# A change to a kernel

A Trainium2 kernel in raw Bass. Each change is traced through the code before it is run; then its result is given, and at the end why.

## The inputs

The reference program's inputs, by name, type and shape:

~~~text
x: float32 [8, 256, 1024]
itok_B_0_2: int32 [8]
itok_B_0_23: int32 [8]
L0_cond_W: float32 [1024, 1024]
L0_cond_lora_A: float32 [5, 1024, 32]
L0_cond_lora_B_w: float32 [1024, 32]
L1_cond_W: float32 [1024, 1024]
L1_cond_b: float32 [1024]
L1_cond_lora_As: float32 [32, 1024, 16]
L1_cond_lora_Bs: float32 [32, 16, 1024]
~~~

## The kernel

This version passes the check below. Parts that the changes do not touch are left out, as marked.

~~~python
from contextlib import ExitStack
import concourse.bass as bass
from concourse import mybir
F32 = mybir.dt.float32
F32R = mybir.dt.float32r
I32 = mybir.dt.int32
ALU = mybir.AluOpType
COPY = mybir.ActivationFunctionType.Copy
P = 128
LORA0_SCALE = 16 / 32
LORA1_SCALE = 32 / 16
def two_layer_lora_kernel(nc, x, label0, slot1, w0, a0, b0w, w1, bias, a1, b1, out):
    B, S, D = x.shape
    NL, _, R0 = a0.shape
    NS, _, R1 = a1.shape
    KT = D // P
    CH = S
    G1 = B * R1
    H = D // 2
    HK = KT // 2
    GR = P // 32
    UB = 48
    assert (S, D, R0, R1, B) == (256, 1024, 32, 16, 8)
    base = (nc.sbuf_base + 31) // 32 * 32
    SLOT = HK * H * 4
    EYE = 23 * SLOT
    INDEX = EYE + P * 4
    B0A1 = INDEX + 256
    U = B0A1 + 1024
    P_HI = U + 3 * S * 4
    P_LO = P_HI + D * 4
# ... lines 32 to 34 left out
    CT = B0_RAW + 12 * R0 * 4
    C = CT + 3 * H * 4
    def at(name, shape, dt, offset):
        size = 4
        for n in shape[1:]:
            size *= n
        assert base + offset + size <= nc.sbuf_usable_end, name
        return nc.alloc_sbuf_tensor_at(name, shape, dt, offset=base + offset)
    def big(name, slot, dt=F32R):
        return at(name, [P, HK, H], dt, slot * SLOT)
    a11, a11_hi, a11_lo = big("a11", 0, F32), big("a11_hi", 1), big("a11_lo", 2)
    b11, b11_hi, b11_lo = big("b11", 3, F32), big("b11_hi", 4), big("b11_lo", 5)
# ... lines 47 to 50 left out
    a21 = big("a21", 14, F32)
# ... lines 52 to 55 left out
    t1, t1_lo, t1_hi = big("t1", 3, F32), big("t1_lo", 3), big("t1_hi", 1)
    t2, t2_lo, t2_hi = big("t2", 7, F32), big("t2_lo", 9), big("t2_hi", 8)
    t3, t3_lo, t3_hi = big("t3", 13, F32), big("t3_lo", 13), big("t3_hi", 10)
    t4, t4_lo, t4_hi = big("t4", 12, F32), big("t4_lo", 12), big("t4_hi", 7)
    s1, s1_lo, s1_hi = big("s1", 14, F32), big("s1_lo", 14), big("s1_hi", 2)
    s2, s2_lo, s2_hi = big("s2", 0, F32), big("s2_lo", 17), big("s2_hi", 16)
    s3, s3_lo, s3_hi = big("s3", 12, F32), big("s3_lo", 12), big("s3_hi", 11)
    s4, s4_lo, s4_hi = big("s4", 6, F32), big("s4_lo", 6), big("s4_hi", 0)
    m1, m17, ym = big("m1", 19, F32), big("m17", 22, F32), big("ym", 9, F32)
# ... lines 65 to 72 left out
    xt = at("xt", [P, 4, HK, P], F32, 10 * SLOT)
    lhs_hi = at("lhs_hi", [P, KT, CH], F32R, 21 * SLOT)
    lhs_lo = at("lhs_lo", [P, KT, CH], F32R, 6 * SLOT)
    s_sum = at("s_sum", [P, 4, HK, P], F32, 8 * SLOT)
# ... lines 77 to 97 left out
    c_hi = at("c_hi", [P, KT, G1], F32R, C)
    c_lo = at("c_lo", [P, KT, G1], F32R, C + KT * G1 * 4)
# ... lines 100 to 110 left out
    with ExitStack() as ctx:
        bank = [ctx.enter_context(nc.psum_tensor(f"bank{n}", [P, 512], F32)) for n in range(8)]
        def sem(name):
            return ctx.enter_context(nc.semaphore(name))
# ... lines 115 to 122 left out
        a21_in = [sem(f"a21_in{j}") for j in range(2)]
# ... lines 124 to 127 left out
        zeroed = sem("zeroed")
# ... lines 129 to 132 left out
        b0a1_done, b0a1_part_made, b0a1_all_made = sem("b0a1_done"), sem("b0a1_part_made"), sem("b0a1_all_made")
        ct_done, ct_made, ct_turned = sem("ct_done"), sem("ct_made"), sem("ct_turned")
        c_hi_made, c_lo_made = sem("c_hi_made"), sem("c_lo_made")
        n_eyed, w0_eyed, turned = sem("n_eyed"), sem("w0_eyed"), sem("turned")
        w1_made, w1_hi_made, w1_lo_made = sem("w1_made"), sem("w1_hi_made"), sem("w1_lo_made")
        w0_hi_made, w0_lo_made = sem("w0_hi_made"), sem("w0_lo_made")
        t_hi_made, t_lo_made = sem("t_hi_made"), sem("t_lo_made")
        T3_AT, T2_AT, T1_AT, T4_AT = 0, 2, 4, 6
        vs_hi_made, vs_lo_made = sem("vs_hi_made"), sem("vs_lo_made")
        S3_AT, S2_AT, S4_AT, S1_AT = 0, 2, 4, 6
        v_done = sem("v_done")
        M1, M7, M6, M2, M3, M5, M4 = range(0, 7 * HK, HK)
        s1_made, s2_made = sem("s1_made"), sem("s2_made")
        s3_made, s4_made = sem("s3_made"), sem("s4_made")
        t1_made, t2_made, t3_made, t4_made = sem("t1_made"), sem("t2_made"), sem("t3_made"), sem("t4_made")
        vm1_made, vm17_made, vy_made = sem("vm1_made"), sem("vm17_made"), sem("vy_made")
# ... lines 149 to 155 left out
        xt_made, s_sum_made = sem("xt_made"), sem("s_sum_made")
# ... lines 157 to 169 left out
        BANK_A, BANK_B, BANK_C, BANK_D, BANK_E, U_BANK = bank[:6]
        LOW = bank[0:4]
        HIGH = [bank[5], bank[4], bank[7], bank[6]]
        TURN_BANK = [bank[6], bank[7], bank[4]]
        Q_BANK = [bank[5], bank[6]]
        C_BANK = [bank[4], bank[5]]
        B0A1_BANK = bank[7]
        CT_BANK = [bank[4], bank[7]]
        C11, C12, C21, C22 = range(4)
        halves = [slice(0, H), slice(H, D)]
        PAIR = [slice(0, 2), slice(2, 4)]
        def quarter(t, g):
            return t[:, HK * (g % 2):HK * (g % 2) + HK, P * (g // 2):P * (g // 2) + P]
        @block.sync
        def _(sp):
            w0_v = w0.rearrange("(b j p) (a i) -> p b j a i", b=2, p=P, a=2)
            w1_v = w1.rearrange("(n t p) (b j k) -> p n t b j k", n=2, p=P, b=2, k=P)
            def load_a(tile, a, b, j, there):
                sp.dma_start(tile[:, j, :], w0_v[:, b, j, a, :]).then_inc(there, 16)
            def load_n(tile, n, b, j, there):
                sp.dma_start(tile[:, j, :, :], w1_v[:, n, :, b, j, :]).then_inc(there, 16)
# ... lines 191 to 196 left out
            sp.dma_start(b0_raw[:, 0:KT, :], b0w.rearrange("(t p) r -> p t r", p=P)).then_inc(b0_in, 16)
            for j in range(HK):
                load_n(n22, 1, 1, j, n22_in[j // 2])
            for j in range(HK):
                load_n(n12, 1, 0, j, n12_in[j // 2])
            for j in range(HK):
                load_a(a21, 1, 0, j, a21_in[j // 2])
            for j in range(HK):
                load_a(a22, 1, 1, j, a22_in[j // 2])
            for j in range(HK):
# ... lines 207 to 214 left out
            def load_x(b):
                for g in range(GR):
                    src = x[bass.DynSlice(b, 1), :, :].rearrange("o (sl sb) (t i) -> sl (o sb t) i", sl=32, i=P)
                    sp.dma_start(raw[32 * g:32 * g + 32, :].rearrange("p (st r) -> p st r", r=32),
                                 src[:, :, 32 * g:32 * g + 32]).then_inc(x_in, 16)
            def load_a0(b):
                lab = sp.value_load(index_ok[0:1, bass.DynSlice(b, 1)], min_val=0, max_val=NL - 1)
                src = a0[bass.DynSlice(lab, 1), :, :].rearrange("o (t p) k -> p (o t) k", p=P)
                sp.dma_start(a0_raw[:, :, :], src).then_inc(a0_in, 16)
            def load_b1(b):
                which = sp.value_load(index_ok[0:1, bass.DynSlice(b + B, 1)], min_val=0, max_val=NS - 1)
                src = b1[bass.DynSlice(which, 1), :, :].rearrange("o r n -> (o r) n")
                sp.dma_start(b1_raw[96:96 + R1, :], src).then_inc(b1_in, 16)
# ... lines 228 to 236 left out
            def store(b, n):
                sp.wait_ge(c_made[n], b + 1)
                dst = out[bass.DynSlice(b, 1), :, H * (n % 2):H * (n % 2) + H].rearrange(
                    "o (p odd) i -> odd (o p) i", odd=2)
                sp.dma_start(dst[n // 2], y[:, n, :]).then_inc(y_out[n], 16)
            def next_adapters(b):
                sp.wait_ge(ac_a0l_made, b + 1)
                load_a0(b + 1)
                sp.wait_ge(b1_lo_made, b + 1)
                load_b1(b + 1)
            def next_x(b):
                sp.wait_ge(xt_made, 4 * b + 8)
                load_x(b + 2)
            def batch(b):
                next_adapters(b)
                next_x(b)
                for n in (C11, C22, C12, C21):
                    store(b, n)
# ... lines 255 to 265 left out
        def _(pool):
            def tt(out_ap, one, other, op, made):
                nc.gpsimd.tensor_tensor(out_ap, one, other, op).then_inc(made, 1)
# ... lines 269 to 273 left out
            def add_eye_n(tile, j, made):
                tt(tile[:, j, j, :], tile[:, j, j, :], eye[:, :], ALU.add, made)
            def add_eye_a(tile, j, made):
                part = tile[:, j, P * j:P * j + P]
                tt(part, part, eye[:, :], ALU.add, made)
# ... lines 279 to 303 left out
            pool.wait_ge(zeroed, 5)
            nc.gpsimd.memset(b1_raw[96:128, :], 0.0).then_inc(zeroed, 1)
            pool.wait_ge(zeroed, 6)
            def adapter_columns(b):
                cols = bass.DynSlice(b * R1, R1)
                nc.gpsimd.tensor_copy(ac[:, :, R0:UB], c_hi[:, :, cols].bitcast(F32)).then_inc(ac_c_made, 1)
                nc.gpsimd.tensor_copy(ac[:, :, 64 + R0:64 + UB], c_lo[:, :, cols].bitcast(F32)).then_inc(ac_c_made, 1)
            def b0a1_columns(b):
                nc.gpsimd.tensor_copy(b0a1[:, :], b0a1_all[:, bass.DynSlice(b * R1, R1)]).then_inc(ac_c_made, 1)
            def sums(b):
                def total(j, one, other, op):
                    nc.gpsimd.tensor_tensor(s_sum[:, j, :, :], one, other, op).then_inc(s_sum_made, 1)
                pool.wait_ge(xt_made, 4 * b + 4)
                total(0, xt[:, 2, :, :], xt[:, 3, :, :], ALU.add)
                pool.wait_ge(s_sum_made, 4 * b + 1)
                total(1, s_sum[:, 0, :, :], xt[:, 0, :, :], ALU.subtract)
                total(2, xt[:, 0, :, :], xt[:, 2, :, :], ALU.subtract)
                pool.wait_ge(s_sum_made, 4 * b + 2)
                total(3, xt[:, 1, :, :], s_sum[:, 1, :, :], ALU.subtract)
            pool.wait_ge(v_done, M3 + HK)
            sums(0)
            pool.wait_ge(c_lo_made, 2)
            adapter_columns(0)
            pool.wait_ge(b0a1_all_made, 1)
            b0a1_columns(0)
            def batch(b):
                pool.wait_ge(u_done, b + 1)
                adapter_columns(b + 1)
                pool.wait_ge(corr_done, b + 1)
                b0a1_columns(b + 1)
                for j in range(4):
                    pool.wait_ge(s_lo_made[j], b + 1)
                sums(b + 1)
            batch(0)
# ... lines 338 to 340 left out
        def _(act):
            def copy(out_ap, in_ap, made, scale=1.0):
                nc.scalar.activation(out_ap, in_ap, COPY, scale=scale).then_inc(made, 1)
            def high(tile, of, part, made):
                copy(tile[:, part, :], of[:, part, :], made)
            def bank_copy(tile, m, ps, made):
                copy(tile[:, m, :], ps[:, :], made)
            for j in range(HK):
# ... lines 349 to 352 left out
                high(a11_hi, a11, j, w0_hi_made)
                act.wait_ge(w1_lo_made, j + 1)
                bank_copy(b11, j, TURN_BANK[j % 3], w1_made)
                if j == 2:
                    act.wait_ge(b0_in, 16)
                    act.wait_ge(zeroed, 1)
                    act.wait_ge(b0s_made, 1)
                    copy(b0_st[:, :, 0:R0], b0_raw[:, :, :], b0_hi_made)
            for j in range(HK):
                act.wait_ge(turned, HK + j + 1)
                bank_copy(b22, j, TURN_BANK[(HK + j) % 3], w1_made)
            for m in range(HK):
                act.wait_ge(v_done, M1 + m + 1)
                bank_copy(m1, m, LOW[m], vm1_made)
            for h in range(2):
                act.wait_ge(t3_made, 2 * h + 2)
                high(t3_hi, t3, PAIR[h], t_hi_made)
                act.wait_ge(s3_made, h + 1)
                high(s3_hi, s3, PAIR[h], vs_hi_made)
            def s2_t2_high(h):
                act.wait_ge(t2_made, h + 1)
                high(t2_hi, t2, PAIR[h], t_hi_made)
                act.wait_ge(s2_made, h + 1)
                high(s2_hi, s2, PAIR[h], vs_hi_made)
            act.wait_ge(turned, 2 * HK)
            s2_t2_high(0)
            for m in range(HK):
                act.wait_ge(v_done, M7 + m + 1)
                bank_copy(m17, m, LOW[m], vm17_made)
            s2_t2_high(1)
            act.wait_ge(a1_in, 16 * B)
            copy(a1_hi[:, :, :], a1_raw[:, :, :, :].rearrange("p t b r -> p t (b r)"), a1_hi_made, LORA1_SCALE)
            for j in range(HK):
                act.wait_ge(turned, 3 * HK + j + 1)
                bank_copy(b21_hi, j, TURN_BANK[j % 3], w1_hi_made)
                act.wait_ge(w1_lo_made, HK + j + 1)
                bank_copy(b21, j, TURN_BANK[j % 3], w1_made)
            act.wait_ge(v_done, M6 + HK)
            for j in range(HK):
                act.wait_ge(a12_in[j], 16)
                high(a12_hi, a12, j, w0_hi_made)
            for m in range(HK):
                bank_copy(ym, m, LOW[m], vy_made)
            def q_half(h):
                act.wait_ge(q_done, h + 1)
                copy(q_part[:, :], Q_BANK[h][64:96, :], q_part_made, LORA0_SCALE)
            def p_high(h):
                act.wait_ge(q_made, h + 1)
                copy(p_hi[0:R0, halves[h]], q[:, :], p_q_made)
                copy(p_hi[64:64 + R0, halves[h]], q[:, :], p_q_made)
# ... lines 403 to 408 left out
            act.wait_ge(a1_lo_made, 1)
            act.wait_ge(ct_done, 1)
            copy(ct[:, 0:H], C_BANK[0][:, :], ct_made)
            act.wait_ge(b0a1_done, 1)
            copy(q_part[:, 0:G1], B0A1_BANK[64:96, 0:G1], b0a1_part_made, LORA0_SCALE)
            act.wait_ge(b0a1_all_made, 1)
            q_half(1)
            p_high(1)
            act.wait_ge(vs_lo_made, S2_AT + 2)
            for h in range(2):
                act.wait_ge(s4_made, h + 1)
                high(s4_hi, s4, PAIR[h], vs_hi_made)
            for h in range(2):
                high(s1_hi, s1, PAIR[h], vs_hi_made)
            for h in range(2):
                act.wait_ge(w0_eyed, HK + 2 * h + 2)
                high(a22_hi, a22, PAIR[h], w0_hi_made)
            for m in range(HK):
                act.wait_ge(v11_made, m + 1)
                copy(v11_hi[:, m, :], v11[:, m, :], v11_hi_made)
            for h in range(2):
                high(t1_hi, t1, PAIR[h], t_hi_made)
            act.wait_ge(t_lo_made, T2_AT + 2)
            for h in range(2):
                act.wait_ge(t4_made, h + 1)
                high(t4_hi, t4, PAIR[h], t_hi_made)
            def a0_high(b):
                act.wait_ge(a0_in, 16 * b + 16)
                copy(ac[:, :, 0:R0], a0_raw[:, :, :], ac_a0h_made)
            def b1_high(b):
                act.wait_ge(b1_in, 16 * b + 16)
                copy(p_hi[32:64, :], b1_raw[96:128, :], b1_hi_made)
                copy(p_hi[96:128, :], b1_raw[96:128, :], b1_hi_made)
            def a_high(b, g):
                act.wait_ge(xt_made, 4 * b + g + 1)
                copy(quarter(lhs_hi, g), xt[:, g, :, :], a_hi_made[g])
            def s_high(b, j):
                act.wait_ge(s_sum_made, 4 * b + j + 1)
                copy(s_hi[:, j, :, :], s_sum[:, j, :, :], s_hi_made[j])
            def vt23_high(m):
                act.wait_ge(vt2_made, m + 1)
                copy(vt2_hi[:, m, :], vt2[:, m, :], vt2_hi_made)
                act.wait_ge(vt3_made, m + 1)
                copy(vt3_hi[:, m, :], vt3[:, m, :], vt3_hi_made)
# ... lines 453 to 520 left out
        def _(dve):
            def tt(out_ap, one, other, op, made):
                nc.vector.tensor_tensor(out_ap, one, other, op).then_inc(made, 1)
            def low(tile, of, hi, part, made):
                tt(tile[:, part, :], of[:, part, :], hi[:, part, :].bitcast(F32), ALU.subtract, made)
# ... lines 526 to 540 left out
            for j in range(HK):
                dve.wait_ge(w1_hi_made, j + 1)
                tt(b11_lo[:, j, :], TURN_BANK[j % 3][:, :], b11_hi[:, j, :].bitcast(F32), ALU.subtract, w1_lo_made)
                dve.wait_ge(w0_hi_made, j + 1)
# ... lines 545 to 550 left out
            dve.wait_ge(b0s_made, 1)
            dve.wait_ge(b0_hi_made, 1)
            tt(b0_st[:, :, 64:64 + R0], b0_raw[:, :, :], b0_st[:, :, 0:R0].bitcast(F32), ALU.subtract, b0_lo_made)
            def t1_t3(j):
                dve.wait_ge(turned, 2 * HK + j + 1)
                dve.wait_ge(w1_made, HK + j + 1)
                tt(t1[:, j, :], TURN_BANK[(2 * HK + j) % 3][:, :], b11[:, j, :], ALU.subtract, t1_made)
                tt(t3[:, j, :], TURN_BANK[(2 * HK + j) % 3][:, :], b22[:, j, :], ALU.subtract, t3_made)
            def t3_low(h):
                dve.wait_ge(t_hi_made, T3_AT + h + 1)
                low(t3_lo, t3, t3_hi, PAIR[h], t_lo_made)
            def s3_low(h):
                dve.wait_ge(vs_hi_made, S3_AT + h + 1)
                low(s3_lo, s3, s3_hi, PAIR[h], vs_lo_made)
            def v11_low(m):
                dve.wait_ge(v11_hi_made, m + 1)
                low(v11_lo, v11, v11_hi, m, v11_lo_made)
            def q_half(h):
                dve.wait_ge(q_part_made, h + 1)
                if h:
                    dve.wait_ge(p_q_made, 2)
                nc.vector.scalar_tensor_tensor(out=q[:, :], in0=Q_BANK[h][0:R0, :], scalar=LORA0_SCALE,
                                               in1=q_part[:, :], op0=ALU.mult, op1=ALU.add).then_inc(q_made, 1)
            def p_low(h):
                dve.wait_ge(p_q_made, 2 * h + 2)
                tt(p_lo[0:R0, halves[h]], q[:, :], p_hi[0:R0, halves[h]].bitcast(F32), ALU.subtract, p_ql_made)
            def s3_sum(h):
                dve.wait_ge(turned, 2 * h + 2)
                dve.wait_ge(w0_eyed, HK)
                dve.wait_ge(a21_in[h], 32)
                tt(s3[:, PAIR[h], :], a21[:, PAIR[h], :], a11[:, PAIR[h], :], ALU.subtract, s3_made)
            def s1_sum(h):
                dve.wait_ge(w0_eyed, HK + 2 * h + 2)
                dve.wait_ge(s3_made, h + 1)
                tt(s1[:, PAIR[h], :], a21[:, PAIR[h], :], a22[:, PAIR[h], :], ALU.add, s1_made)
            def t2_sum(h):
                dve.wait_ge(t1_made, 2 * h + 2)
                tt(t2[:, PAIR[h], :], b22[:, PAIR[h], :], t1[:, PAIR[h], :], ALU.subtract, t2_made)
            def s2_sum(h):
                dve.wait_ge(s1_made, h + 1)
                tt(s2[:, PAIR[h], :], s1[:, PAIR[h], :], a11[:, PAIR[h], :], ALU.subtract, s2_made)
            def t2_low(h):
                dve.wait_ge(t_hi_made, T2_AT + h + 1)
                low(t2_lo, t2, t2_hi, PAIR[h], t_lo_made)
            def s2_low(h):
                dve.wait_ge(vs_hi_made, S2_AT + h + 1)
                low(s2_lo, s2, s2_hi, PAIR[h], vs_lo_made)
            def s1_low(h):
                dve.wait_ge(vs_hi_made, S1_AT + h + 1)
                dve.wait_ge(s2_made, h + 1)
                low(s1_lo, s1, s1_hi, PAIR[h], vs_lo_made)
            def a22_low(h):
                dve.wait_ge(w0_hi_made, 2 * HK + h + 1)
                dve.wait_ge(s1_made, h + 1)
                low(a22_lo, a22, a22_hi, PAIR[h], w0_lo_made)
            def b22_low(h):
                dve.wait_ge(w1_hi_made, 2 * HK + h + 1)
                dve.wait_ge(t2_made, h + 1)
                low(b22_lo, b22, b22_hi, PAIR[h], w1_lo_made)
            def s4_sum(h):
                dve.wait_ge(s2_made, h + 1)
                tt(s4[:, PAIR[h], :], s2[:, PAIR[h], :], a12[:, PAIR[h], :], ALU.subtract, s4_made)
            def t4_sum(h):
                dve.wait_ge(t2_made, h + 1)
                dve.wait_ge(w1_made, 2 * HK + 2 * h + 2)
                tt(t4[:, PAIR[h], :], b21[:, PAIR[h], :], t2[:, PAIR[h], :], ALU.subtract, t4_made)
            t1_t3(0)
            t1_t3(1)
            s3_sum(0)
            t1_t3(2)
            t3_low(0)
            s3_low(0)
            t1_t3(3)
            s3_sum(1)
            t3_low(1)
            s3_low(1)
            for h in range(2):
                s1_sum(h)
                s2_sum(h)
                t2_sum(h)
                t2_low(h)
                s2_low(h)
            raw_a1 = a1_raw[:, :, :, :].rearrange("p t b r -> p t (b r)")
            dve.wait_ge(a1_hi_made, 1)
            nc.vector.scalar_tensor_tensor(out=a1_lo[:, :, :], in0=raw_a1, scalar=LORA1_SCALE,
                                           in1=a1_hi[:, :, :].bitcast(F32), op0=ALU.mult,
                                           op1=ALU.subtract).then_inc(a1_lo_made, 1)
            tt(a1d[:, :, :], raw_a1[:, HK:KT, :], raw_a1[:, 0:HK, :], ALU.subtract, a1d_made)
            for j in range(HK):
                dve.wait_ge(w1_hi_made, HK + j + 1)
                tt(b21_lo[:, j, :], TURN_BANK[j % 3][:, :], b21_hi[:, j, :].bitcast(F32), ALU.subtract, w1_lo_made)
            for j in range(HK):
                dve.wait_ge(w0_hi_made, HK + j + 1)
                low(a12_lo, a12, a12_hi, j, w0_lo_made)
            q_half(0)
            b22_low(0)
            b22_low(1)
            dve.wait_ge(a1d_made, 1)
            dve.wait_ge(a1_hi_made, 2)
            nc.vector.scalar_tensor_tensor(out=a1d_lo[:, :, :], in0=a1d[:, :, :], scalar=LORA1_SCALE,
                                           in1=a1d_hi[:, :, :].bitcast(F32), op0=ALU.mult,
                                           op1=ALU.subtract).then_inc(a1_lo_made, 1)
            p_low(0)
            s4_sum(0)
            s4_sum(1)
            t4_sum(0)
            t4_sum(1)
            dve.wait_ge(b0a1_part_made, 1)
            nc.vector.scalar_tensor_tensor(out=b0a1_all[:, :], in0=B0A1_BANK[0:R0, 0:G1], scalar=LORA0_SCALE,
                                           in1=q_part[:, 0:G1], op0=ALU.mult, op1=ALU.add).then_inc(b0a1_all_made, 1)
            q_half(1)
            p_low(1)
            for h in range(2):
                dve.wait_ge(vs_hi_made, S4_AT + h + 1)
                low(s4_lo, s4, s4_hi, PAIR[h], vs_lo_made)
            def v11_sum(m):
                dve.wait_ge(v_done, M2 + m + 1)
                dve.wait_ge(vm1_made, m + 1)
                tt(v11[:, m, :], HIGH[m][:, :], m1[:, m, :], ALU.add, v11_made)
            v11_sum(0)
            v11_sum(1)
            s1_low(0)
            v11_sum(2)
            s1_low(1)
            v11_sum(3)
            for h in range(2):
                a22_low(h)
            for m in range(HK):
                v11_low(m)
            for h in range(2):
                dve.wait_ge(t_hi_made, T1_AT + h + 1)
                low(t1_lo, t1, t1_hi, PAIR[h], t_lo_made)
            def turn_x(b, quarters):
                dve.wait_ge(x_in, 64 * b + 64)
                rows = raw[:, :].rearrange("p (sb odd h e r) -> p odd h sb e r", sb=GR, odd=2, h=2, e=HK)
                for n in quarters:
                    nc.vector.transpose(xt[:, n, :, :].rearrange("p e (s sb) -> p sb e s", sb=GR).bitcast(I32),
                                        rows[:, n // 2, n % 2].bitcast(I32)).then_inc(xt_made, 1)
            def vt23(m):
                dve.wait_ge(v_done, M3 + m + 1)
                dve.wait_ge(vm17_made, m + 1)
                tt(vt2[:, m, :], HIGH[m][:, :], m17[:, m, :], ALU.add, vt2_made)
                dve.wait_ge(vt2_made, m + 1)
                dve.wait_ge(v11_lo_made, m + 1)
                tt(vt3[:, m, :], vt2[:, m, :], v11[:, m, :], ALU.subtract, vt3_made)
            def vt23_low(m):
                dve.wait_ge(vt2_hi_made, m + 1)
                low(vt2_lo, vt2, vt2_hi, m, vt2_lo_made)
                dve.wait_ge(vt3_hi_made, m + 1)
                dve.wait_ge(vt3_made, m + 1)
                low(vt3_lo, vt3, vt3_hi, m, vt3_lo_made)
            vt23(0)
            vt23(1)
            for h in range(2):
                dve.wait_ge(t_hi_made, T4_AT + h + 1)
                low(t4_lo, t4, t4_hi, PAIR[h], t_lo_made)
            vt23(2)
            dve.wait_ge(q_done, 2)
            turn_x(0, range(1))
            vt23(3)
            turn_x(0, range(1, 4))
            for m in range(HK):
                vt23_low(m)
            for h in range(2):
                dve.wait_ge(c_hi_made, h + 1)
                tt(c_lo[:, HK * h:HK * h + HK, :], CT_BANK[h][:, :].rearrange("p (t n) -> p t n", t=HK),
                   c_hi[:, HK * h:HK * h + HK, :].bitcast(F32), ALU.subtract, c_lo_made)
            def a0_low(b):
                dve.wait_ge(ac_a0h_made, b + 1)
                tt(ac[:, :, 64:64 + R0], a0_raw[:, :, :], ac[:, :, 0:R0].bitcast(F32), ALU.subtract, ac_a0l_made)
            def b1_low(b):
                dve.wait_ge(b1_hi_made, 2 * b + 2)
                tt(p_lo[32:64, :], b1_raw[96:128, :], p_hi[96:128, :].bitcast(F32), ALU.subtract, b1_lo_made)
            def a_low(b, g):
                dve.wait_ge(a_hi_made[g], b + 1)
                tt(quarter(lhs_lo, g), xt[:, g, :, :], quarter(lhs_hi, g).bitcast(F32), ALU.subtract, a_lo_made[g])
            def s_low(b, j):
                dve.wait_ge(s_hi_made[j], b + 1)
                tt(s_lo[:, j, :, :], s_sum[:, j, :, :], s_hi[:, j, :, :].bitcast(F32), ALU.subtract, s_lo_made[j])
            def turn_next(b, quarters):
                for g in quarters:
                    dve.wait_ge(a_lo_made[g], b)
                    turn_x(b, (g,))
            def u_total(b):
                dve.wait_ge(u_part_made, b + 1)
                tt(u_sum[:, :], U_BANK[0:64, 0:S], u_part[:, :], ALU.add, u_sum_made)
            def h_and_low(b):
                dve.wait_ge(corr_done, b + 1)
                tt(u_sum[32:UB, :], BANK_E[32:UB, 0:S], u_sum[32:UB, :], ALU.add, h_made)
                dve.wait_ge(u_hi_made, b + 1)
                tt(u_st[64:64 + UB, :], u_sum[0:UB, :], u_st[0:UB, :].bitcast(F32), ALU.subtract, u_lo_made)
            a0_low(0)
            for g in range(4):
                a_low(0, g)
            for j in range(4):
                s_low(0, j)
            b1_low(0)
            def v22_vt1(m):
                dve.wait_ge(v22_hi_made, m + 1)
                tt(v22_lo[:, m, :], LOW[m][:, :], v22_hi[:, m, :].bitcast(F32), ALU.subtract, v22_lo_made)
                tt(vt1[:, m, :], LOW[m][:, :], vt2[:, m, :], ALU.subtract, vt1_made)
            def v21_vt4(m):
                dve.wait_ge(v_done, M4 + m + 1)
                dve.wait_ge(vy_made, m + 1)
                tt(v21[:, m, :], HIGH[m][:, :], ym[:, m, :], ALU.add, v21_made)
                dve.wait_ge(v21_made, m + 1)
                tt(vt4[:, m, :], v21[:, m, :], vt2[:, m, :], ALU.subtract, vt4_made)
# ... lines 758 to 773 left out
            def batch(b, first, final):
# ... lines 775 to 779 left out
                if not first:
                    dve.wait_ge(c_made[C21], b)
                tt(u2_sum[:, :], BANK_B[:, :], m1_sum[:, :], ALU.add, u2_made)
                if not final:
                    dve.wait_ge(s_sum_made, 4 * b + 4)
                    turn_next(b + 1, range(2))
                if first:
                    dve.wait_ge(zeroed, 4)
                else:
                    dve.wait_ge(u_lo_made, b)
                u_total(b)
                if not final:
                    turn_next(b + 1, range(2, 4))
                    a_low(b + 1, 0)
# ... lines 794 to 809 left out
                def quarter_out(n, ps, other):
                    dve.wait_ge(c_done[n], b + 1)
                    if not first:
                        dve.wait_ge(y_out[n], 16 * b)
                    tt(y[:, n, :], ps[:, :], other[:, :], ALU.add, c_made[n])
# ... lines 815 to 827 left out
        def _(pe):
            def mm(ps, lhsT, rhs, start, stop, more=False):
                return nc.tensor.matmul(ps, lhsT, rhs, start=start, stop=stop, skip_group_check=more)
            def warm_up(turns):
                for n in range(turns):
                    nc.tensor.transpose(Q_BANK[0][:, P * (n % 4):P * (n % 4) + P], eye[:, :], eye[:, :])
            def row_tile(tile, j, m):
                return tile[:, j, P * m:P * m + P]
            def turn(tile, j, n, eyed=0):
                ps, old = TURN_BANK[n % 3], n - 3
                if 0 <= old < 2 * HK:
                    pe.wait_ge(w1_made, old + 1)
                elif 2 * HK <= old < 3 * HK:
                    pe.wait_ge(t3_made, old - 2 * HK + 1)
                elif old >= 3 * HK:
                    pe.wait_ge(w1_made, old - HK + 1)
                for t in sorted(range(HK), key=lambda o: eyed > 0 and o == j):
                    if eyed and t == j:
                        pe.wait_ge(n_eyed, eyed)
                    last = nc.tensor.transpose(ps[:, P * t:P * t + P], tile[:, j, t, :], eye[:, :])
                last.then_inc(turned, 1)
            def turn_b11(j):
                pe.wait_ge(n11_in[j], 16)
                turn(n11, j, j, j + 1)
            def turn_b22(j):
                pe.wait_ge(n22_in[j // 2], 32)
                turn(n22, j, HK + j, HK + j + 1)
            def turn_b12(j):
                pe.wait_ge(n12_in[j // 2], 32)
                turn(n12, j, 2 * HK + j)
            def turn_b21(j):
                pe.wait_ge(n21_in[j], 16)
                turn(n21, j, 3 * HK + j)
            def step(ps, a, b, j, m, start, stop, more=False):
                hi, lo = row_tile(a[0], j, m), row_tile(a[1], j, m)
                mm(ps[:, :], hi, b[0][:, j, :], start, False, more)
                mm(ps[:, :], hi, b[1][:, j, :], False, False, more)
                return mm(ps[:, :], lo, b[0][:, j, :], False, stop, more)
            def row_product(ps, a, b, m, start, done):
                for j in range(HK):
                    last = step(ps, a, b, j, m, start and j == 0, j == HK - 1, not start)
                last.then_inc(done, 1)
# ... lines 870 to 873 left out
            def vm1(j, rows):
                pe.wait_ge(w1_lo_made, j + 1)
                pe.wait_ge(w0_lo_made, j + 1)
                for m in rows:
                    last = step(LOW[m], A11, B11, j, m, j == 0, j == HK - 1)
                    if j == HK - 1:
                        last.then_inc(v_done, 1)
            def by_halves(h, a, b, m, done):
                for j in (2 * h, 2 * h + 1):
                    last = step(LOW[m], a, b, j, m, False, j == HK - 1, True)
                if h == 1:
                    last.then_inc(done, 1)
            def q_step(ps, k, b, j, start, stop):
                mm(ps[:, :], b0_st[:, k, :], b[0][:, j, :], start, False)
                return mm(ps[:, :], b0_st[:, k, :], b[1][:, j, :], False, stop)
            def c_step(ps, a, b, j, start, stop):
                mm(ps[:, :], a[0], b[0][:, j, :], start, False)
                mm(ps[:, :], a[0], b[1][:, j, :], False, False)
                return mm(ps[:, :], a[1], b[0][:, j, :], False, stop)
            def c_first(half, b):
                for j in range(HK):
                    k = HK * half + j
                    last = c_step(C_BANK[0], (a1_hi[:, k, :], a1_lo[:, k, :]), b, j, k == 0, k == KT - 1)
                return last
# ... lines 898 to 904 left out
            turn_b11(3)
            vm1(1, range(HK))
            turn_b22(0)
            vm1(2, range(HK))
            turn_b22(1)
            turn_b22(2)
            vm1(3, range(0, 2))
            turn_b22(3)
            turn_b12(0)
            vm1(3, range(2, HK))
            turn_b12(1)
            turn_b12(2)
            pe.wait_ge(b0_lo_made, 1)
            for j in range(HK):
                q_step(Q_BANK[0], j, B11, j, j == 0, False)
            turn_b12(3)
            for h in range(2):
                pe.wait_ge(vs_lo_made, S3_AT + h + 1)
                pe.wait_ge(t_lo_made, T3_AT + h + 1)
                for m in range(HK):
                    if h == 0:
                        pe.wait_ge(vm1_made, m + 1)
                    by_halves(h, S3, T3, m, v_done)
            for h in range(2):
                pe.wait_ge(vs_lo_made, S2_AT + h + 1)
                pe.wait_ge(t_lo_made, T2_AT + h + 1)
                for m in range(HK):
                    if h == 0:
                        pe.wait_ge(vm17_made, m + 1)
                    by_halves(h, S2, T2, m, v_done)
                if h == 0:
                    for j in range(HK - 1):
                        turn_b21(j)
            turn_b21(HK - 1)
            pe.wait_ge(w1_lo_made, 2 * HK)
            for j in range(HK):
                last = q_step(Q_BANK[0], HK + j, B21, j, False, j == HK - 1)
            last.then_inc(q_done, 1)
            pe.wait_ge(a1_lo_made, 1)
            pe.wait_ge(w1_made, 3 * HK)
            c_first(0, A11)
            pe.wait_ge(w0_lo_made, 2 * HK)
            c_first(1, A12).then_inc(ct_done, 1)
            for k in range(KT):
# ... lines 949 to 951 left out
            for j in range(HK):
                q_step(Q_BANK[1], j, T3, j, j == 0, False)
            pe.wait_ge(w1_lo_made, 2 * HK + 2)
            for j in range(HK):
                last = q_step(Q_BANK[1], KT + j, B22, j, False, j == HK - 1)
# ... lines 957 to 1001 left out
            def u_product():
                for k in range(KT):
                    mm(U_BANK[:, 0:S], ac[:, k, :], lhs_hi[:, k, :], k == 0, False)
                    done = mm(U_BANK[:, 0:S], ac[:, k, :], lhs_lo[:, k, :], False, k == KT - 1)
                done.then_inc(u_done, 1)
            def corr():
                mm(BANK_E[32:UB, 0:S], b0a1[:, :], u_sum[0:R0, :], True, True).then_inc(corr_done, 1)
            def low_rank(ps, t, h, done, start=False, on_top=False):
                rows = slice(P * t, P * t + P)
                mm(ps[:, :], u_st[:, rows], p_lo[:, halves[h]], start, False, on_top)
                mm(ps[:, :], u_st[:, rows], p_hi[:, halves[h]], False, True, on_top).then_inc(done, 1)
            def product(ps, left, right, start, done=None):
                for k in range(HK):
                    (a_h, a_l), (b_h, b_l) = left(k), right(k)
                    mm(ps[:, :], a_h, b_h, start and k == 0, False, not start)
                    mm(ps[:, :], a_h, b_l, False, False, not start)
                    last = mm(ps[:, :], a_l, b_h, False, k == HK - 1, not start)
                if done is not None:
                    last.then_inc(done, 1)
            def a_of(g):
                def left(k):
                    kt, rows = HK * (g % 2) + k, slice(P * (g // 2), P * (g // 2) + P)
                    return lhs_hi[:, kt, rows], lhs_lo[:, kt, rows]
                return left
            def s_of(j):
                return lambda k: (s_hi[:, j - 1, k, :], s_lo[:, j - 1, k, :])
            def of(hi, lo):
                return lambda k: (hi[:, k, :], lo[:, k, :])
# ... lines 1030 to 1101 left out
_INS = ["x", "itok_B_0_2", "itok_B_0_23", "L0_cond_W", "L0_cond_lora_A", "L0_cond_lora_B_w",
        "L1_cond_W", "L1_cond_b", "L1_cond_lora_As", "L1_cond_lora_Bs"]
def kernel(**inputs):
# ... lines 1105 to 1111 left out
    for name in _INS:
        a = _np.ascontiguousarray(inputs[name])
        arrays[f"in_{name}"] = a
        args.append(nc.dram_tensor(f"in_{name}", a.shape, _mybir.dt.from_np(a.dtype), kind="ExternalInput").ap())
    out = nc.dram_tensor("out", inputs["x"].shape, _mybir.dt.float32, kind="ExternalOutput").ap()
# ... lines 1117 to 1120 left out
~~~

## The check

Each version is built for the chip and then run in the instruction-level simulator with its race detector on. The run must end, and the outputs must be finite and agree with the reference within bounds. A version can fail by a data race, a semaphore race, a deadlock, NaN or inf, wrong values, a read of memory that it has not written, or a refusal by the build. The simulator fills memory that was never written with NaN and refuses most reads of bytes that still belong to an earlier tile. The race detector takes semaphore waits and drains, with what follows from them, as order. Queue order serves between TensorE's matmuls and transposes, except in the row-tile case below; on another engine it does not order a compute instruction's write after an earlier compute instruction's read, whatever the distance. It also counts as data races, when nothing orders them, two engines on one PSUM bank and 32-partition quadrant, reads included; two matmuls from different row tiles of one tiling mode into one bank and quadrant; and two Pool instructions in which different Q7 cores both read or both write the same 16 partitions, the cores being counted from each operand's start partition. A wait on an engine's compute instruction covers its earlier compute instructions. Most reads of SBUF or PSUM bytes last written under another tensor's name are refused, padding included.

## Change 1, to the kernel above

~~~diff
--- before.py
+++ after.py
@@ -139,7 +139,7 @@
         t_hi_made, t_lo_made = sem("t_hi_made"), sem("t_lo_made")
         T3_AT, T2_AT, T1_AT, T4_AT = 0, 2, 4, 6
         vs_hi_made, vs_lo_made = sem("vs_hi_made"), sem("vs_lo_made")
-        S3_AT, S2_AT, S4_AT, S1_AT = 0, 2, 4, 6
+        S3_AT, S2_AT, S1_AT, S4_AT = 0, 2, 4, 6
         v_done = sem("v_done")
         M1, M7, M6, M2, M3, M5, M4 = range(0, 7 * HK, HK)
         s1_made, s2_made = sem("s1_made"), sem("s2_made")
@@ -197,10 +197,12 @@
             sp.dma_start(b0_raw[:, 0:KT, :], b0w.rearrange("(t p) r -> p t r", p=P)).then_inc(b0_in, 16)
             for j in range(HK):
                 load_n(n22, 1, 1, j, n22_in[j // 2])
+            for j in range(0, 2):
+                load_a(a21, 1, 0, j, a21_in[0])
             for j in range(HK):
                 load_n(n12, 1, 0, j, n12_in[j // 2])
-            for j in range(HK):
-                load_a(a21, 1, 0, j, a21_in[j // 2])
+            for j in range(2, HK):
+                load_a(a21, 1, 0, j, a21_in[1])
             for j in range(HK):
                 load_a(a22, 1, 1, j, a22_in[j // 2])
             for j in range(HK):
@@ -320,8 +322,6 @@
                 total(2, xt[:, 0, :, :], xt[:, 2, :, :], ALU.subtract)
                 pool.wait_ge(s_sum_made, 4 * b + 2)
                 total(3, xt[:, 1, :, :], s_sum[:, 1, :, :], ALU.subtract)
-            pool.wait_ge(v_done, M3 + HK)
-            sums(0)
             pool.wait_ge(c_lo_made, 2)
             adapter_columns(0)
             pool.wait_ge(b0a1_all_made, 1)
@@ -361,14 +361,22 @@
             for j in range(HK):
                 act.wait_ge(turned, HK + j + 1)
                 bank_copy(b22, j, TURN_BANK[(HK + j) % 3], w1_made)
-            for m in range(HK):
-                act.wait_ge(v_done, M1 + m + 1)
-                bank_copy(m1, m, LOW[m], vm1_made)
-            for h in range(2):
+            def m1_copies(rows):
+                for m in rows:
+                    act.wait_ge(v_done, M1 + m + 1)
+                    bank_copy(m1, m, LOW[m], vm1_made)
+            def s3_high(h):
+                act.wait_ge(s3_made, h + 1)
+                high(s3_hi, s3, PAIR[h], vs_hi_made)
+            def t3_high(h):
                 act.wait_ge(t3_made, 2 * h + 2)
                 high(t3_hi, t3, PAIR[h], t_hi_made)
-                act.wait_ge(s3_made, h + 1)
-                high(s3_hi, s3, PAIR[h], vs_hi_made)
+            m1_copies(range(2))
+            s3_high(0)
+            t3_high(0)
+            m1_copies(range(2, HK))
+            s3_high(1)
+            t3_high(1)
             def s2_t2_high(h):
                 act.wait_ge(t2_made, h + 1)
                 high(t2_hi, t2, PAIR[h], t_hi_made)
@@ -385,14 +393,11 @@
             for j in range(HK):
                 act.wait_ge(turned, 3 * HK + j + 1)
                 bank_copy(b21_hi, j, TURN_BANK[j % 3], w1_hi_made)
-                act.wait_ge(w1_lo_made, HK + j + 1)
                 bank_copy(b21, j, TURN_BANK[j % 3], w1_made)
             act.wait_ge(v_done, M6 + HK)
             for j in range(HK):
                 act.wait_ge(a12_in[j], 16)
                 high(a12_hi, a12, j, w0_hi_made)
-            for m in range(HK):
-                bank_copy(ym, m, LOW[m], vy_made)
             def q_half(h):
                 act.wait_ge(q_done, h + 1)
                 copy(q_part[:, :], Q_BANK[h][64:96, :], q_part_made, LORA0_SCALE)
@@ -409,29 +414,34 @@
             act.wait_ge(a1_lo_made, 1)
             act.wait_ge(ct_done, 1)
             copy(ct[:, 0:H], C_BANK[0][:, :], ct_made)
+            for h in range(2):
+                high(s1_hi, s1, PAIR[h], vs_hi_made)
             act.wait_ge(b0a1_done, 1)
             copy(q_part[:, 0:G1], B0A1_BANK[64:96, 0:G1], b0a1_part_made, LORA0_SCALE)
-            act.wait_ge(b0a1_all_made, 1)
-            q_half(1)
-            p_high(1)
             act.wait_ge(vs_lo_made, S2_AT + 2)
             for h in range(2):
                 act.wait_ge(s4_made, h + 1)
                 high(s4_hi, s4, PAIR[h], vs_hi_made)
-            for h in range(2):
-                high(s1_hi, s1, PAIR[h], vs_hi_made)
+            act.wait_ge(b0a1_all_made, 1)
+            q_half(1)
+            p_high(1)
+            for m in range(HK):
+                bank_copy(ym, m, LOW[m], vy_made)
             for h in range(2):
                 act.wait_ge(w0_eyed, HK + 2 * h + 2)
                 high(a22_hi, a22, PAIR[h], w0_hi_made)
-            for m in range(HK):
+            def v11_high(m):
                 act.wait_ge(v11_made, m + 1)
                 copy(v11_hi[:, m, :], v11[:, m, :], v11_hi_made)
             for h in range(2):
                 high(t1_hi, t1, PAIR[h], t_hi_made)
+            for m in range(HK - 1):
+                v11_high(m)
             act.wait_ge(t_lo_made, T2_AT + 2)
             for h in range(2):
                 act.wait_ge(t4_made, h + 1)
                 high(t4_hi, t4, PAIR[h], t_hi_made)
+            v11_high(HK - 1)
             def a0_high(b):
                 act.wait_ge(a0_in, 16 * b + 16)
                 copy(ac[:, :, 0:R0], a0_raw[:, :, :], ac_a0h_made)
@@ -551,10 +561,12 @@
             dve.wait_ge(b0s_made, 1)
             dve.wait_ge(b0_hi_made, 1)
             tt(b0_st[:, :, 64:64 + R0], b0_raw[:, :, :], b0_st[:, :, 0:R0].bitcast(F32), ALU.subtract, b0_lo_made)
-            def t1_t3(j):
+            def t1_sum(j):
+                dve.wait_ge(w1_made, j + 1)
+                tt(t1[:, j, :], TURN_BANK[(2 * HK + j) % 3][:, :], b11[:, j, :], ALU.subtract, t1_made)
+            def t3_sum(j):
                 dve.wait_ge(turned, 2 * HK + j + 1)
                 dve.wait_ge(w1_made, HK + j + 1)
-                tt(t1[:, j, :], TURN_BANK[(2 * HK + j) % 3][:, :], b11[:, j, :], ALU.subtract, t1_made)
                 tt(t3[:, j, :], TURN_BANK[(2 * HK + j) % 3][:, :], b22[:, j, :], ALU.subtract, t3_made)
             def t3_low(h):
                 dve.wait_ge(t_hi_made, T3_AT + h + 1)
@@ -609,25 +621,31 @@
                 low(b22_lo, b22, b22_hi, PAIR[h], w1_lo_made)
             def s4_sum(h):
                 dve.wait_ge(s2_made, h + 1)
+                dve.wait_ge(w0_lo_made, HK + 2 * h + 2)
                 tt(s4[:, PAIR[h], :], s2[:, PAIR[h], :], a12[:, PAIR[h], :], ALU.subtract, s4_made)
             def t4_sum(h):
                 dve.wait_ge(t2_made, h + 1)
                 dve.wait_ge(w1_made, 2 * HK + 2 * h + 2)
                 tt(t4[:, PAIR[h], :], b21[:, PAIR[h], :], t2[:, PAIR[h], :], ALU.subtract, t4_made)
-            t1_t3(0)
-            t1_t3(1)
             s3_sum(0)
-            t1_t3(2)
+            t3_sum(0)
+            t3_sum(1)
+            t1_sum(0)
+            t1_sum(1)
+            s3_low(0)
             t3_low(0)
-            s3_low(0)
-            t1_t3(3)
             s3_sum(1)
+            t3_sum(2)
+            t3_sum(3)
+            s3_low(1)
             t3_low(1)
-            s3_low(1)
             for h in range(2):
+                if h == 1:
+                    t1_sum(2)
+                    t1_sum(3)
+                t2_sum(h)
                 s1_sum(h)
                 s2_sum(h)
-                t2_sum(h)
                 t2_low(h)
                 s2_low(h)
             raw_a1 = a1_raw[:, :, :, :].rearrange("p t b r -> p t (b r)")
@@ -636,50 +654,61 @@
                                            in1=a1_hi[:, :, :].bitcast(F32), op0=ALU.mult,
                                            op1=ALU.subtract).then_inc(a1_lo_made, 1)
             tt(a1d[:, :, :], raw_a1[:, HK:KT, :], raw_a1[:, 0:HK, :], ALU.subtract, a1d_made)
-            for j in range(HK):
-                dve.wait_ge(w1_hi_made, HK + j + 1)
+            def b21_low(j):
+                dve.wait_ge(w1_made, 2 * HK + j + 1)
                 tt(b21_lo[:, j, :], TURN_BANK[j % 3][:, :], b21_hi[:, j, :].bitcast(F32), ALU.subtract, w1_lo_made)
+            b21_low(0)
+            b21_low(1)
+            t4_sum(0)
+            b21_low(2)
+            b21_low(3)
             for j in range(HK):
                 dve.wait_ge(w0_hi_made, HK + j + 1)
                 low(a12_lo, a12, a12_hi, j, w0_lo_made)
+            t4_sum(1)
             q_half(0)
             b22_low(0)
             b22_low(1)
+            s4_sum(0)
+            s4_sum(1)
+            p_low(0)
             dve.wait_ge(a1d_made, 1)
             dve.wait_ge(a1_hi_made, 2)
             nc.vector.scalar_tensor_tensor(out=a1d_lo[:, :, :], in0=a1d[:, :, :], scalar=LORA1_SCALE,
                                            in1=a1d_hi[:, :, :].bitcast(F32), op0=ALU.mult,
                                            op1=ALU.subtract).then_inc(a1_lo_made, 1)
-            p_low(0)
-            s4_sum(0)
-            s4_sum(1)
-            t4_sum(0)
-            t4_sum(1)
             dve.wait_ge(b0a1_part_made, 1)
             nc.vector.scalar_tensor_tensor(out=b0a1_all[:, :], in0=B0A1_BANK[0:R0, 0:G1], scalar=LORA0_SCALE,
                                            in1=q_part[:, 0:G1], op0=ALU.mult, op1=ALU.add).then_inc(b0a1_all_made, 1)
+            s1_low(0)
+            s1_low(1)
             q_half(1)
-            p_low(1)
             for h in range(2):
                 dve.wait_ge(vs_hi_made, S4_AT + h + 1)
                 low(s4_lo, s4, s4_hi, PAIR[h], vs_lo_made)
+            p_low(1)
+            def t1_low(h):
+                dve.wait_ge(t_hi_made, T1_AT + h + 1)
+                low(t1_lo, t1, t1_hi, PAIR[h], t_lo_made)
+            def t4_low(h):
+                dve.wait_ge(t_hi_made, T4_AT + h + 1)
+                low(t4_lo, t4, t4_hi, PAIR[h], t_lo_made)
             def v11_sum(m):
                 dve.wait_ge(v_done, M2 + m + 1)
                 dve.wait_ge(vm1_made, m + 1)
                 tt(v11[:, m, :], HIGH[m][:, :], m1[:, m, :], ALU.add, v11_made)
             v11_sum(0)
+            a22_low(0)
+            a22_low(1)
             v11_sum(1)
-            s1_low(0)
             v11_sum(2)
-            s1_low(1)
+            t1_low(0)
+            t1_low(1)
             v11_sum(3)
-            for h in range(2):
-                a22_low(h)
+            t4_low(0)
+            t4_low(1)
             for m in range(HK):
                 v11_low(m)
-            for h in range(2):
-                dve.wait_ge(t_hi_made, T1_AT + h + 1)
-                low(t1_lo, t1, t1_hi, PAIR[h], t_lo_made)
             def turn_x(b, quarters):
                 dve.wait_ge(x_in, 64 * b + 64)
                 rows = raw[:, :].rearrange("p (sb odd h e r) -> p odd h sb e r", sb=GR, odd=2, h=2, e=HK)
@@ -699,22 +728,21 @@
                 dve.wait_ge(vt3_hi_made, m + 1)
                 dve.wait_ge(vt3_made, m + 1)
                 low(vt3_lo, vt3, vt3_hi, m, vt3_lo_made)
-            vt23(0)
-            vt23(1)
-            for h in range(2):
-                dve.wait_ge(t_hi_made, T4_AT + h + 1)
-                low(t4_lo, t4, t4_hi, PAIR[h], t_lo_made)
-            vt23(2)
             dve.wait_ge(q_done, 2)
-            turn_x(0, range(1))
-            vt23(3)
-            turn_x(0, range(1, 4))
+            for m in range(HK):
+                vt23(m)
+                turn_x(0, (m,))
             for m in range(HK):
                 vt23_low(m)
-            for h in range(2):
-                dve.wait_ge(c_hi_made, h + 1)
-                tt(c_lo[:, HK * h:HK * h + HK, :], CT_BANK[h][:, :].rearrange("p (t n) -> p t n", t=HK),
-                   c_hi[:, HK * h:HK * h + HK, :].bitcast(F32), ALU.subtract, c_lo_made)
+            dve.wait_ge(xt_made, 4)
+            def first_sum(j, one, other, op):
+                tt(s_sum[:, j, :, :], one, other, op, s_sum_made)
+            first_sum(0, xt[:, 2, :, :], xt[:, 3, :, :], ALU.add)
+            first_sum(2, xt[:, 0, :, :], xt[:, 2, :, :], ALU.subtract)
+            dve.wait_ge(s_sum_made, 2)
+            first_sum(1, s_sum[:, 0, :, :], xt[:, 0, :, :], ALU.subtract)
+            dve.wait_ge(s_sum_made, 3)
+            first_sum(3, xt[:, 1, :, :], s_sum[:, 1, :, :], ALU.subtract)
             def a0_low(b):
                 dve.wait_ge(ac_a0h_made, b + 1)
                 tt(ac[:, :, 64:64 + R0], a0_raw[:, :, :], ac[:, :, 0:R0].bitcast(F32), ALU.subtract, ac_a0l_made)
@@ -739,9 +767,13 @@
                 tt(u_sum[32:UB, :], BANK_E[32:UB, 0:S], u_sum[32:UB, :], ALU.add, h_made)
                 dve.wait_ge(u_hi_made, b + 1)
                 tt(u_st[64:64 + UB, :], u_sum[0:UB, :], u_st[0:UB, :].bitcast(F32), ALU.subtract, u_lo_made)
-            a0_low(0)
             for g in range(4):
                 a_low(0, g)
+            for h in range(2):
+                dve.wait_ge(c_hi_made, h + 1)
+                tt(c_lo[:, HK * h:HK * h + HK, :], CT_BANK[h][:, :].rearrange("p (t n) -> p t n", t=HK),
+                   c_hi[:, HK * h:HK * h + HK, :].bitcast(F32), ALU.subtract, c_lo_made)
+            a0_low(0)
             for j in range(4):
                 s_low(0, j)
             b1_low(0)
@@ -780,14 +812,15 @@
                 if not first:
                     dve.wait_ge(c_made[C21], b)
                 tt(u2_sum[:, :], BANK_B[:, :], m1_sum[:, :], ALU.add, u2_made)
+                if first:
+                    dve.wait_ge(zeroed, 4)
+                    u_total(b)
                 if not final:
                     dve.wait_ge(s_sum_made, 4 * b + 4)
                     turn_next(b + 1, range(2))
-                if first:
-                    dve.wait_ge(zeroed, 4)
-                else:
+                if not first:
                     dve.wait_ge(u_lo_made, b)
-                u_total(b)
+                    u_total(b)
                 if not final:
                     turn_next(b + 1, range(2, 4))
                     a_low(b + 1, 0)
@@ -838,9 +871,9 @@
                 if 0 <= old < 2 * HK:
                     pe.wait_ge(w1_made, old + 1)
                 elif 2 * HK <= old < 3 * HK:
-                    pe.wait_ge(t3_made, old - 2 * HK + 1)
+                    pe.wait_ge(t1_made, old - 2 * HK + 1)
                 elif old >= 3 * HK:
-                    pe.wait_ge(w1_made, old - HK + 1)
+                    pe.wait_ge(w1_lo_made, old - 2 * HK + 1)
                 for t in sorted(range(HK), key=lambda o: eyed > 0 and o == j):
                     if eyed and t == j:
                         pe.wait_ge(n_eyed, eyed)
@@ -905,19 +938,20 @@
             turn_b11(3)
             vm1(1, range(HK))
             turn_b22(0)
-            vm1(2, range(HK))
             turn_b22(1)
+            vm1(2, range(0, 2))
             turn_b22(2)
-            vm1(3, range(0, 2))
+            vm1(2, range(2, HK))
             turn_b22(3)
             turn_b12(0)
+            turn_b12(1)
+            vm1(3, range(0, 2))
+            turn_b12(2)
             vm1(3, range(2, HK))
-            turn_b12(1)
-            turn_b12(2)
+            turn_b12(3)
             pe.wait_ge(b0_lo_made, 1)
             for j in range(HK):
                 q_step(Q_BANK[0], j, B11, j, j == 0, False)
-            turn_b12(3)
             for h in range(2):
                 pe.wait_ge(vs_lo_made, S3_AT + h + 1)
                 pe.wait_ge(t_lo_made, T3_AT + h + 1)
@@ -932,12 +966,13 @@
                     if h == 0:
                         pe.wait_ge(vm17_made, m + 1)
                     by_halves(h, S2, T2, m, v_done)
+                    if h == 1 and m == 2:
+                        turn_b21(HK - 1)
                 if h == 0:
                     for j in range(HK - 1):
                         turn_b21(j)
-            turn_b21(HK - 1)
-            pe.wait_ge(w1_lo_made, 2 * HK)
-            for j in range(HK):
+            for j in range(HK):
+                pe.wait_ge(w1_lo_made, HK + j + 1)
                 last = q_step(Q_BANK[0], HK + j, B21, j, False, j == HK - 1)
             last.then_inc(q_done, 1)
             pe.wait_ge(a1_lo_made, 1)
~~~

### Trace

1. Hunks in order.
- `S1_AT, S4_AT`: places of s1 and s4 in `vs_hi_made`/`vs_lo_made` swap.
- SP: the first two `a21` loads precede the n12 loads.
- Pool: `wait_ge(v_done, M3 + HK)` and `sums(0)` go.
- ACT: m1 copies split, s3/t3 highs interleaved; the `w1_lo_made` wait in the b21 loop goes; the s1 highs move up to after `ct_done`; s4 highs precede q_half(1); ym copies move after p_high(1); v11 highs follow the t1 highs.
- DVE: `t1_t3` splits; t2_sum precedes s1_sum; `b21_low` waits `w1_made`; t4_sum, s4_sum, p_low, s1_low, a22_low, t1_low and t4_low move; turn_x interleaves with vt23; `first_sum` x4 is new (s_sum, xt, `s_sum_made`); c_lo and a0_low follow a_low; u_total(0) moves up.
- PE: `turn` waits `t1_made` and `w1_lo_made`; turns are reordered; q_step waits per j.

2. Counters of the swap. ACT increments `vs_hi_made` as s3 (1, 2), s2 (3, 4), s1 (5, 6), s4 (7, 8). DVE lows run s3, s2, s1, s4. S1_AT = 4 and S4_AT = 6 agree. `t_hi_made` and `t_lo_made` keep the order t3, t2, t1, t4.

3. TURN_BANK reuse. turn_b12(3) has n = 11, old = 8, and waits `t1_made` >= 1. DVE runs s3_sum(0), t3_sum(0), t3_sum(1), t1_sum(0); these need `turned` 9 and 10, which PE posts before. t1_sum has no `turned` wait, but t3_sum(j) precedes it on DVE with `turned, 2 * HK + j + 1`. As t1_sum(j) follows t3_sum(j), `t1_made` covers both reads of the bank. turn_b21(0), (1), (2) wait `t1_made` 2, 3, 4. turn_b21(3), n = 15, old = 12, waits `w1_lo_made` >= 5, which is b21_low(0); that waited `w1_made` 9, so ACT's two reads of bank 6 are over. The ring closes.

4. Could that ring deadlock? turn_b21(3) stands after m = 2 of h = 1. b21_low(0) needs ACT's b21 copy 0, which needs `turned` 13 (posted in h = 0), s2_t2_high(1) and the m17 copies at `v_done` 8. None needs turn 16. ACT's j = 3 needs `turned` 16, and PE gets there once `w1_lo_made` is 5. No cycle.

5. Is slot 2 free for the earlier `s1_hi`? a11_lo lies there, read by vm1 and by `c_first(0, A11)`. `act.wait_ge(ct_done, 1)` stands before the copies and covers both. s1 itself is covered by ACT's earlier `s2_made` waits. s1_lo is in place at slot 14, behind `vs_hi_made` and `s2_made`.

6. t4_sum(0) now comes early and writes slot 12, where s3_lo was. Are the PE reads of S3 finished? b21_low(0) waited for an ACT copy that follows `act.wait_ge(v_done, M7 + m + 1)` up to 8, so they are. s4_sum gains `w0_lo_made, HK + 2 * h + 2`, met by DVE's own earlier a12 lows.

7. `q` is rewritten by q_half(1) after p_low(0) read it on the same engine. ACT's q_half(1) waits `b0a1_all_made`, a DVE instruction after p_low(0), and DVE waits `q_part_made` 2. That orders the pair.

8. The ym copies come later and read LOW. The t1 highs on ACT follow them, so any product that needs `t1_lo` follows them also; the PE lines for M5 are left out. DVE's v21 waits `vy_made`. ym's slot 9 held t2_lo, finished at `v_done` 12. s3_high(1) now waits only `v_done` 4 and `s3_made` 2, no longer `t3_made` 4; what else slot 11 holds is on left-out lines, so nothing is claimed.

9. DVE tail. turn_x(0, (m,)) writes xt at slot 10 over t3_hi; `q_done, 2` stands before it. a22_low(0) runs after v11_sum(0): its `w0_hi_made` 9 comes from ACT after the ym copies, which need q and s4 work already behind. t1_low and t4_low find ACT at t_hi 5..8; t4_high needs v11_made 3 only through v11_high(2), and v11_sum(2) is earlier. No cycle.

10. `first_sum`. s_sum is slot 8, earlier t2_hi; DVE has waited `v_done` 20 in vt23(3), so that PE read is over. xt is covered by `xt_made, 4`. Values are the same as Pool's: 0 = xt2 + xt3, 1 = sum0 - xt0, 2 = xt0 - xt2, 3 = xt1 - sum1.

11. Who consumes `s_sum_made`, and by which number? The order of increments is now:
- 1: part 0
- 2: part 2
- 3: part 1, issued after `dve.wait_ge(s_sum_made, 2)`
- 4: part 3, after the wait for 3

ACT's reader is unchanged: `act.wait_ge(s_sum_made, 4 * b + j + 1)` then `copy(s_hi[:, j, :, :], s_sum[:, j, :, :], ...)`. For b = 0: j = 0 waits 1, correct. j = 1 waits 2, which says part 0 and part 2 are written, not part 1. j = 2 waits 3, correct. j = 3 waits 4, correct.

12. Does something else order `s_high(0, 1)` after part 1? Pool's old `sums` wrote 0, 1, 2, 3, so its number was the part. With 2 as the threshold, DVE is only released to start part 1 by that same value. The next increment, 3, is not waited on until j = 2. The printed ACT waits nearby (`xt_made`, `vt2_made`, `vt3_made`, `a0_in`, `b1_in`) are all for work before `first_sum` or for DMA. The Trainium skill's architecture page says engines run in parallel and synchronize only through semaphores. So ACT's read of `s_sum[:, 1]` and DVE's write of it are unordered on the printed lines. The ACT call order is left out; a wait there on a later DVE result could hide it, and none is printed.

13. For b >= 1, Pool's `sums` keeps 0, 1, 2, 3 and starts after `s_lo_made[j]`, so its thresholds agree, and the DVE and Pool increments are ordered.

14. Remaining places. a_low(0, g) writes lhs_lo at slot 6, where s4 was, after `v_done` 20. c_lo later delays Pool's adapter_columns(0). u_total(0) keeps `zeroed, 4` and waits `u_part_made` 1; no cycle appears in the printed lines.

15. Weighing: the part order 0, 2, 1, 3 against ACT's threshold j + 1 leaves one read unordered with its write. If ACT comes very early, it would read bytes last written under another tensor's name, a refused read; otherwise the lack of order, which exists on every schedule, should be reported as a data race. The slot 11 question stays a lesser doubt, of the same kind. The forecast is a data race on `s_sum[:, 1]` between DVE and ACT, with the unseen ACT call order as the main reservation.

Verdict before the run: it fails with a data race (chance of passing: 20 in 100).

### Result

The version failed with a data race.

~~~text
RaceCondition: Single-core race (core 0)
READ(s_sum_123) without proper synchronization with prior op WRITE(s_sum_123) which is DVE instruction #103, but this READ is only synchronized with DVE instructions through #102.
Prior Instruction I-1245 : DVE TensorTensor wait:S[s_sum_made]>=2 out=[dt.float32@s_sum_123_set+512:[[2048, 128], [1, 512]]] in=[dt.float32@s_sum_123_set:[[2048, 128], [1, 512]], dt.float32@xt_120_set:[[2048, 128], [1, 512]]] op=AluOpType.subtract  update:S[s_sum_made]++1
Current Instruction I-847 : ACT Activation wait:S[s_sum_made]>=2 out=[dt.float32r@s_hi_124_set+512:[[2048, 128], [1, 512]]] in=[dt.float32@s_sum_123_set+512:[[2048, 128], [1, 512]], 0, 1, 0] func=ActivationFunctionType.Copy  update:S[s_hi_made1]++1
~~~

## Trying a fix

Steps 11 and 12 found this fault: I-1245 is `first_sum(1, ...)`, DVE #103 at `s_sum_123_set+512`; I-847 is `s_high(0, 1)`, whose wait for 2 covers only through #102, `first_sum(2, ...)`. The repair must make part 1 the second increment, matching ACT and Pool's `sums`.

~~~diff
--- before.py
+++ after.py
@@ -739,8 +739,8 @@
                 tt(s_sum[:, j, :, :], one, other, op, s_sum_made)
             first_sum(0, xt[:, 2, :, :], xt[:, 3, :, :], ALU.add)
+            dve.wait_ge(s_sum_made, 1)
+            first_sum(1, s_sum[:, 0, :, :], xt[:, 0, :, :], ALU.subtract)
             first_sum(2, xt[:, 0, :, :], xt[:, 2, :, :], ALU.subtract)
             dve.wait_ge(s_sum_made, 2)
-            first_sum(1, s_sum[:, 0, :, :], xt[:, 0, :, :], ALU.subtract)
-            dve.wait_ge(s_sum_made, 3)
             first_sum(3, xt[:, 1, :, :], s_sum[:, 1, :, :], ALU.subtract)
             def a0_low(b):
~~~

Increments 1 to 4 now stand for parts 0 to 3, so each ACT threshold covers its own part. The waits for 1 and 2 cover the inputs of parts 1 and 3, and the final count stays 4, so no deadlock is added. The risk is a second fault hidden behind the first, such as the slot 11 doubt of step 8 or an order on left-out lines. That leaves a pass likely, not certain. Chance of passing: 77 in 100.

The patched version passed the check.

The run confirms that numbering the increments by part cures the race in the simulator; the patched version was not run on a chip. DVE keeps the first sums, and the total stays 4. The repair did not have to make part 1 the second increment: with the order 0, 2, 1, 3 kept, a wait for 3 on ACT before `s_high(0, 1)` would also cover part 1 (not run). What it gives up is the issue of part 2 before part 1, so part 2 now stands behind the wait for part 0. The printed lines show no second place to mend, and the change's other hunks were not tested alone.

## Why change 1 failed

`s_sum_made` is a count, but ACT uses it as a part number: `s_high` waits `4 * b + j + 1` and then reads part j. That holds only if part j makes increment j + 1. The removed `sums(0)` on Pool issued parts 0, 1, 2, 3, which protected the same ACT lines before the change. The Trainium skill's architecture page says engines synchronize only through semaphores, so on a chip ACT could read stale or half-written sums (not run).

The trace in hindsight. Steps 11 and 12 decided it. Step 8's list for `s3_high(1)` leaves out `t3_made` 2, which ACT has passed in `t3_high(0)`. The order it describes is still right, because `s3_made` 2 implies `t3_made` 2: `s3_sum(1)` follows `t3_sum(1)` on DVE. Step 12's reservation rested on the left-out ACT call order; the message shows that nothing there ordered the pair. Step 8's slot 11 doubt also rested on left-out lines; the patched version leaves `s3_high` alone and passed, which settles it for the simulator.

To carry over. When work that increments a counting semaphore is reordered, on the same engine or on another, list the new increments by buffer part and compare them with each consumer that uses the count as a part index.
